# A change to a kernel

A Trainium2 kernel in raw Bass. Each change is traced through the code before it is run; then its result is given, and at the end why.

## The inputs

The reference program's inputs, by name, type and shape:

~~~text
x: float32 [32, 32, 512]
cond_128: float32 [32, 128]
fside_S_0: float32 [32]
L0_cond_weight: float32 [32, 8, 9]
L0_cond_c_weight: float32 [32, 128]
L0_ffn_w_gate: float32 [8, 170, 64]
L0_ffn_w_up: float32 [8, 170, 64]
L0_ffn_w_down: float32 [8, 64, 170]
L1_cond_W0: float32 [128, 128]
L1_cond_b0: float32 [128]
L1_cond_W1: float32 [128, 128]
L1_cond_b1: float32 [128]
L1_cond_W2: float32 [128, 8]
L1_cond_b2: float32 [8]
L1_cond_weight: float32 [8, 32, 32, 1]
L1_cond_bias_k: float32 [8, 32]
L1_ffn_gate_w: float32 [32, 512]
L1_ffn_expert_w: float32 [32, 512, 512]
L1_ffn_expert_b: float32 [32, 512]
~~~

## The kernel

This version passes the check below. Parts that the changes do not touch are left out, as marked.

~~~python
import concourse.bass as bass
from concourse import mybir
from contextlib import ExitStack
F32 = mybir.dt.float32
F32R = mybir.dt.float32r
BF16 = mybir.dt.bfloat16
I32 = mybir.dt.int32
U32 = mybir.dt.uint32
ALU = mybir.AluOpType
ACT = mybir.ActivationFunctionType
AX = mybir.AxisListType
P = 128
NB, CH, D = 32, 32, 512
TOK = NB * CH
NT = TOK // P
# ... lines 16 to 19 left out
OCT = 8
IN8, HID8, OUT8 = D // OCT, 170, D // OCT
OB = P // OCT
HC = -(-HID8 // OB)
HALF = TOK // 2
TPH = NT // 2
BW = HC * IN8
KC = 8
E = 32
DC = D // P
U = 8
NW = 2 * U
# ... lines 32 to 50 stand in the diff
    "nets": (("cond", NB), ("cwt", CH), ("w0", P), ("w1", P), ("w2", KC), ("b01", 2), ("rows", CH + KC)),
    "mix": (("perm", OCT * P // 2), ("wrep", CH * KC), ("bkr", KC)),
    "kept": (("cbf", CB_W // 2), ("gwt", DC * E), ("rec", NT * 2 * 4)),
}
NETS, MIX, KEPT = (sum(w for _, w in GROUPS[g]) for g in ("nets", "mix", "kept"))
def split(ap, group):
    out, at = [], 0
    for _, w in GROUPS[group]:
# ... lines 59 to 61 left out
def build_adaln_ffn(nc, a):
    ctx = ExitStack()
    with ctx:
# ... lines 65 to 67 left out
        r_tab = dram("r_tab", (2 * TOK, D), F32)
        r_tab_v = r_tab.rearrange("(p j k) d -> p j k d", j=NT, k=2)
        slots = dram("slots", ((CHUNKS + 1) * P * E, 4), I32)
        slots_v = slots.rearrange("(c p e) w -> c p e w", p=P, e=E)
# ... lines 72 to 77 left out
        def put(name, shape, dt, at):
            return nc.alloc_sbuf_tensor_at(name, shape, dt, offset=at)
        def own(name, shape, dt):
            n = 4 if dt != BF16 else 2
            for s in shape[1:]:
                n *= s
            return put(name, shape, dt, region(n))
        class Cursor:
            def __init__(self, at, size):
                self.at, self.end = at, at + size
            def put(self, name, shape, dt):
                n = 4 if dt != BF16 else 2
                for s in shape[1:]:
                    n *= s
                t = put(name, shape, dt, self.at)
                self.at += -(-n // 32) * 32
                assert self.at <= self.end, name
                return t
        MB = R * HC * P * 4
        YB = R * TOK * 4
# ... lines 98 to 135 left out
        prod = sw.put("prod", [P, CH, KC], F32)
        aggt = sw.put("aggt", [P, CH], F32)
        convt = put("convt", [P, 2, R, P], F32, r_yr)
        ex = Cursor(r_w, EARLY * DC * D * 4 + 2 * MB + 2 * YB + 2 * HC * HALF * 4 + HC * D * 4)
        wbuf = ex.put("wbuf", [P, NW, DC, D], F32)
# ... lines 141 to 147 stand in the diff
        cbf, gwt, rec = split(kept[:], "kept")
        cbf = cbf.bitcast(BF16)
        gwt = gwt.rearrange("p (c e) -> p c e", e=E)
# ... lines 151 to 158 stand in the diff
        attx = own("attx", [P, NT, KC], F32)
        aggb = own("aggb", [P, NT], F32)
        wsc = own("wsc", [P, 3], F32)
        thr = own("thr", [P, 3], F32)
        nthr = own("nthr", [P, 3], F32)
# ... lines 164 to 166 left out
        ix = own("ix", [P, 8], U32)
        oh = own("oh", [P, 2, E], F32)
        gap_th = own("gap_th", [P, 2], F32)
        gap, th = gap_th[:, 0:1], gap_th[:, 1:2]
        comb = own("comb", [P, NT, E], F32)
# ... lines 172 to 183 stand in the diff
        PG, PU = bank[2:4], bank[5:7]
        PD = (bank[4], bank[7])
        G, UU, DN = bank[0:2], bank[2:4], bank[5:7]
        BY, BT = bank[4], bank[7]
        EBB = (DN[0], G[1], UU[1], DN[1])
        XT, RS = bank[0:2], bank[2:4]
# ... lines 190 to 193 left out
        def sem(name):
            return ctx.enter_context(nc.semaphore(name))
        wc_in, cf_in, nets_in, mix_in, sel_in, kept_in, eb_in = (
            sem(s) for s in ("wc_in", "cf_in", "nets_in", "mix_in", "sel_in", "kept_in", "eb_in"))
        base_in = [sem(f"base_in{m}") for m in range(3)]
        XPG = (0, 1, 2, 4, 8)
# ... lines 200 to 206 stand in the diff
        att_mm, att_max, att_exp, att_done = (sem(s) for s in ("att_mm", "att_max", "att_exp", "att_done"))
        attx_mm, attx_done, mix_done = (sem(s) for s in ("attx_mm", "attx_done", "mix_done"))
        asum_done, scale_mm, thr_done, tern_done = (sem(s) for s in ("asum_done", "scale_mm", "thr_done", "tern_done"))
        pg_mm, pg_done, pu_mm, pu_done, pd_mm, pd_done = (sem(s) for s in ("pg_mm", "pg_done", "pu_mm", "pu_done", "pd_mm", "pd_done"))
        conv_mm, convt_done, y0hi_done, y0lo_done = (sem(s) for s in ("conv_mm", "convt_done", "y0hi_done", "y0lo_done"))
        g_mm, u_mm, silu_done, h_done, hhi_done, hlo_done = (sem(s) for s in ("g_mm", "u_mm", "silu_done", "h_done", "hhi_done", "hlo_done"))
        d_mm, acc_done = sem("d_mm"), sem("acc_done")
        y_mm, y_done, yt_mm, yt_done, lg_mm = (sem(s) for s in ("y_mm", "y_done", "yt_mm", "yt_done", "lg_mm"))
        y_stored = [sem(f"y_stored{i}") for i in range(2)]
        gap_done, th_done, choice_done, pos_mm, slots_done, combt_done, eb_mm, acc2_done = (
            sem(s) for s in ("gap_done", "th_done", "choice_done", "pos_mm", "slots_done", "combt_done", "eb_mm", "acc2_done"))
        recs_out = sem("recs_out")
# ... lines 219 to 236 stand in the diff
        def batches_by(i):
            return min(len(BATCHES), (i + 1) * len(BATCHES) // (TABLES - 1))
# ... lines 239 to 241 left out
        def _(sp):
# ... lines 243 to 250 left out
            sp.dma_start(kept[:], a["kept"]).then_inc(kept_in, 16)
            sp.dma_start(eb[:], a["eb"]).then_inc(eb_in, 16)
# ... lines 253 to 316 stand in the diff
        @block.gpsimd
        def _(pool):
            for g in range(NT):
                pool.wait_ge(y0hi_done, g + 1)
                nc.gpsimd.tensor_tensor(y0lo[:, :, P * g:P * (g + 1)], convt[:, g % 2], y0hi[:, :, P * g:P * (g + 1)].bitcast(F32), ALU.subtract).then_inc(y0lo_done, 1)
# ... lines 322 to 332 stand in the diff
                                            in_=rec[:, j, k], in_offset=None).then_inc(recs_out, 16)
# ... lines 334 to 372 stand in the diff
            act.dma_start(cf[:], a["cf"]).then_inc(cf_in, 16)
            for m in range(3):
# ... lines 375 to 377 left out
                nc.scalar.activation(mag[:], base[:, m], ACT.Abs, accum_out=asum[:, m:m + 1]).then_inc(asum_done, 1)
            for hm, bcol, h, hd in ((h1_mm, 0, h1, h1_done), (h2_mm, 1, h2, h2_done)):
                act.wait_ge(hm, 1)
                nc.scalar.activation(h[:], BY[:, NB * bcol:NB * (bcol + 1)], ACT.Gelu, bias=b01[:, bcol:bcol + 1]).then_inc(hd, 1)
                if bcol == 0:
                    act.wait_ge(cb_mm, 1)
                    for h_ in range(2):
                        nc.scalar.activation(cb[:].rearrange("p n c -> p (n c)")[:, 512 * h_:512 * (h_ + 1)], CBB[h_][:], ACT.Copy).then_inc(cb_done, 1)
            def conv_hi(g):
                act.wait_ge(convt_done, g + 1)
                nc.scalar.activation(y0hi[:, :, P * g:P * (g + 1)], convt[:, g % 2], ACT.Copy).then_inc(y0hi_done, 1)
# ... lines 389 to 394 left out
            def down_table(k):
                act.wait_ge(pd_mm, k + 1)
# ... lines 397 to 434 left out
            def combt_evac(half):
# ... lines 436 to 438 left out
                nc.scalar.activation(combT[:, TPH * half:TPH * (half + 1)].rearrange("e j t -> e (j t)"),
                                     (G[1], BY)[half][0:E, :], ACT.Copy).then_inc(combt_done, 1)
            def weight_tanh(j):
                act.wait_ge(gap_done, j + 1)
                nc.scalar.activation(th, gap, ACT.Tanh, scale=0.5).then_inc(th_done, 1)
            act.wait_ge(tern_done, 3)
            for half in range(2):
# ... lines 446 to 466 left out
                if half == 0:
                    weight_tanh(TPH - 2)
            combt_evac(0)
            weight_tanh(NT - 2)
            y_evac(NT - 1)
# ... lines 472 to 494 stand in the diff
            act.wait_ge(out_done, 16 * NT)
        @block.vector
        def _(dve):
            chain = [0]
            def link(*results):
                for ins in results:
                    chain[0] += 1
                    ins.then_inc(dve_chain, 1)
                dve.wait_ge(dve_chain, chain[0])
            dve.wait_ge(cf_in, 16)
            dve.wait_ge(ctx_mm, 1)
            nc.vector.tensor_tensor(diag[:], BT[0:NB, 0:CH].unsqueeze(1).to_broadcast([NB, NB, CH]),
                                    ident[0:NB, 0:NB].unsqueeze(2).to_broadcast([NB, NB, CH]), ALU.mult).then_inc(diag_done, 1)
            def scales(m0, m1):
                dve.wait_ge(scale_mm, min(m0 + 1, 2))
                link(nc.vector.tensor_scalar(wsc[:, m0:m1], BT[:, 32 + m0:32 + m1], 1.0 / (OCT * HID8 * IN8), None, ALU.mult))
                nc.vector.engine_nop().then_inc(thr_done, 1)
                link(nc.vector.tensor_scalar(thr[:, m0:m1], wsc[:, m0:m1], 0.5, None, ALU.mult),
                     nc.vector.tensor_scalar(nthr[:, m0:m1], wsc[:, m0:m1], -0.5, None, ALU.mult))
            def quantize(m):
                link(nc.vector.tensor_scalar(low[:], base[:, m], nthr[:, m:m + 1], None, ALU.is_lt))
                nc.vector.scalar_tensor_tensor(tern[:, m], base[:, m], thr[:, m:m + 1], low[:], ALU.is_gt, ALU.subtract).then_inc(tern_done, 1)
# ... lines 517 to 567 left out
            def hidden(n):
# ... lines 569 to 573 left out
                nc.vector.tensor_tensor(htmp[:, n % 2], UU[n % 2][:], stmp[:, n % 2], ALU.mult).then_inc(h_done, 1)
            def hid_lo(n):
                dve.wait_ge(hhi_done, n + 1)
                nc.vector.tensor_tensor(hlo[:, n % HC], htmp[:, n % 2], hhi[:, n % HC].bitcast(F32), ALU.subtract).then_inc(hlo_done, 1)
            def acc_evac(j):
                if j == 0:
                    dve.wait_ge(acc_in, 16)
                dve.wait_ge(d_mm, j + 1)
                nc.vector.scalar_tensor_tensor(acc[:, j], DN[j % 2][:], sud[:, 0:1], acc[:, j], ALU.mult, ALU.add).then_inc(acc_done, 1)
            def choose(j):
                dve.wait_ge(lg_mm, j + 1)
                link(nc.vector.max(mx[:], logit_bank(j)[:, 0:E]))
                nc.vector.tensor_tensor(gap, mx[:, 0:1], mx[:, 1:2], ALU.subtract).then_inc(gap_done, 1)
# ... lines 587 to 589 left out
                nc.vector.tensor_tensor(amat[:, j], oh[:, 0], oh[:, 1], ALU.add).then_inc(amat_done, 1)
            def weigh(j):
# ... lines 592 to 594 left out
                nc.vector.scalar_tensor_tensor(comb[:, j], oh[:, 1], rec[:, j, 1, 2:3].bitcast(F32), comb[:, j], ALU.mult, ALU.add).then_inc(choice_done, 1)
            def place(j):
                dve.wait_ge(pos_mm, j + 1)
                link(nc.vector.scalar_tensor_tensor(lg[:], position_bank(j)[:, E:2 * E], float(E), iota, ALU.mult, ALU.add))
                for k in range(2):
                    link(nc.vector.scalar_tensor_tensor(junk[:], iota, ix[:, k:k + 1], lg[:], ALU.is_equal, ALU.mult, accum_out=sidf[:, k:k + 1]))
                nc.vector.tensor_copy(sid[:, j], sidf[:]).then_inc(slots_done, 1)
                dve.wait_ge(slots_done, j + 1)
# ... lines 603 to 608 stand in the diff
                    n = half * HC + c
                    hidden(n)
# ... lines 611 to 614 left out
                    if half == 1:
# ... lines 616 to 618 left out
                            choose(TPH - 1)
                        if c == 6:
# ... lines 621 to 627 stand in the diff
                        choose(j - 2)
                        weigh(j - 2)
# ... lines 630 to 636 left out
            weigh(NT - 2)
            place(NT - 2)
# ... lines 639 to 710 stand in the diff
                nc.vector.tensor_tensor(acc[:, j], acc[:, j], parts[:, j, 1], ALU.add).then_inc(sum_done, 1)
        @block.tensor
        def _(pe):
            mm = nc.tensor.matmul
# ... lines 715 to 723 left out
            def table(k, m, banks, made, used):
# ... lines 725 to 729 left out
                v.then_inc(made, 1)
# ... lines 731 to 735 left out
            mm(BT[0:NB, 0:CH], ones[0:1, 0:NB], rows[0:1, 0:CH], start=False, stop=True).then_inc(ctx_mm, 1)
            mm(BY[:, 0:NB], w0s, cond, start=True, stop=True).then_inc(h1_mm, 1)
            for b in range(1, NPT):
                conv(0, b)
            def scale(m0, m1):
# ... lines 741 to 777 left out
            def hidden(n, half):
# ... lines 779 to 784 left out
                for banks, tab, used, made in ((G, mg, silu_done, g_mm), (UU, mu, h_done, u_mm)):
# ... lines 786 to 791 left out
                    v.then_inc(made, 1)
            def y(j):
# ... lines 794 to 796 left out
                mm(BY[:], bd[:, j], acc[:, j], start=True, stop=True).then_inc(y_mm, 1)
            def yt(j):
# ... lines 799 to 804 left out
            def logits(j):
# ... lines 806 to 813 left out
            def positions(j):
# ... lines 815 to 817 left out
                for t in range(j):
                    mm(position_bank(j)[:, E:2 * E], cbf[:, B_ONE:B_ONE + P], amat[:, t], start=(t == 0), stop=False)
                mm(position_bank(j)[:, E:2 * E], cbf[:, B_UP:B_UP + P], amat[:, j], start=(j == 0), stop=True).then_inc(pos_mm, 1)
            def bias(j):
                if j >= TPH:
# ... lines 823 to 829 stand in the diff
                        **({6: (positions, j - 2)} if t >= 2 else {})}
            def weights_across(half):
                pe.wait_ge(choice_done, (half + 1) * TPH)
                if half == 1:
# ... lines 834 to 837 left out
            def down(j):
                half, t = divmod(j, TPH)
                if j >= 2:
# ... lines 841 to 846 stand in the diff
                for c in range(HC):
                    if t == 0:
                        pe.wait_ge(hhi_done, half * HC + c + 1)
                        pe.wait_ge(hlo_done, half * HC + c + 1)
                    for part, h in enumerate((hhi, hlo)):
                        v = mm(DN[j % 2][:], h[:, c, P * t:P * (t + 1)], md[:, c], start=(c == 0 and part == 0), stop=(c == HC - 1 and part == 1))
                    if c == HC - 1:
                        v.then_inc(d_mm, 1)
# ... lines 855 to 857 left out
            for half in range(2):
# ... lines 859 to 870 left out
                pe.wait_ge(pd_done, OCT)
# ... lines 872 to 881 left out
            positions(NT - 1)
            weights_across(1)
            for j in range(2, TPH):
                bias(j)
# ... lines 886 to 943 stand in the diff
    x = i["x"]
    out = {}
    xp = np.zeros((R, CH, NB, QW), f)
# ... lines 947 to 990 left out
    S = np.zeros((OCT, OCT, OCT), f)
    S[0, 0, 0] = 1
    for n in range(1, OCT):
        S[0, n, n] = S[n, 0, n] = 1
        S[n, n, 0] = -1
# ... lines 996 to 1006 left out
    cf = np.zeros((P, CF_W), f)
    cf[:, C_ID:C_ID + P] = np.eye(P)
    cf[:, C_IO:C_IO + E] = np.arange(E)
    cf[:, C_MK:C_MK + NPT] = np.arange(P)[:, None] // CH == np.arange(NPT)
# ... lines 1011 to 1016 stand in the diff
    o["cbf"] = bf16_bits(cb)
    rec = np.zeros((P, NT, 2, 4), np.int32)
    tok = np.arange(TOK).reshape(NT, P).T
# ... lines 1020 to 1040 left out
~~~

## The check

Each version is built for the chip and then run in the instruction-level simulator with its race detector on. The run must end, and the outputs must be finite and agree with the reference within bounds. A version can fail by a data race, a semaphore race, a deadlock, NaN or inf, wrong values, a read of memory that it has not written, or a refusal by the build. The simulator fills memory that was never written with NaN and refuses most reads of bytes that still belong to an earlier tile.

## Change 1, to the kernel above

~~~diff
--- before.py
+++ after.py
@@ -32,19 +32,34 @@
 EARLY, MIDDLE = 3, 12
 LAG = 5
 XU = 2
-G0 = E // U
-PACE = 12
 CHUNKS = TOK // P
-XMAX = 16
-assert PACE >= U and G0 % 2 == 0 and 2 * TOK // P <= XMAX
+XMAX = 32
+assert 2 * TOK // P + E // 2 <= XMAX
 PADROW = 1 << 20
+NA, NQ, QUAD, PAIR = 16, 4, P // 4, P // 2
+FULL_A, EXTRA, FULL_B, PAIRS, QUADS = NQ, 1, NA - NQ, 4, 2
+TS = FULL_A + EXTRA + FULL_B + PAIRS + QUADS
+FIRST_B = FULL_A + EXTRA + FULL_B
+assert NA + 2 * PAIRS + 4 * QUADS == E and NA <= NW
+BIG = float(1 << 20)
+def groups(t):
+    if t == FULL_A:
+        return [(QUAD * q, QUAD, q, 1) for q in range(NQ)]
+    if t < FIRST_B:
+        return [(0, P, t - (t > FULL_A), 0)]
+    if t < FIRST_B + PAIRS:
+        return [(PAIR * q, PAIR, 2 * (t - FIRST_B) + q, 0) for q in range(2)]
+    return [(QUAD * q, QUAD, 2 * PAIRS + 4 * (t - FIRST_B - PAIRS) + q, 0) for q in range(4)]
+def released(b):
+    return max(t for t in range(FIRST_B) if any(g[2] == b for g in groups(t))) + 1
 C_ID = 0
 C_IO = C_ID + P
 C_MK = C_IO + E
 C_TRI = C_MK + NPT
 C_THR = C_TRI + E
 C_ONE = C_THR + CHUNKS
-CF_W = C_ONE + P
+C_PC = C_ONE + P
+CF_W = C_PC + 1
 B_UP, B_ONE = 0, P
 CB_W = 2 * P
 GROUPS = {
@@ -141,7 +156,15 @@
         yg = [ex.put(f"yg{i}", [P, D], F32) for i in range(U)]
         xT = [ex.put(f"xT{i}", [P, DC, P], F32) for i in range(2)]
         res = [ex.put(f"res{i}", [P, D], F32) for i in range(U)]
-        recs = ex.put("recs", [P, E + XU, 4], I32)
+        recs = ex.put("recs", [P, TS + XU, 4], I32)
+        counts = ex.put("counts", [E, 4], F32)
+        cnt, incl, excl, cap = (counts[:, i:i + 1] for i in range(4))
+        more = ex.put("more", [E, 1], F32)
+        before = ex.put("before", [E, XMAX], F32)
+        inside = ex.put("inside", [E, XMAX], F32)
+        lst = ex.put("lst", [1, 4 * XMAX + 1], F32)
+        todo = ex.put("todo", [1, 2 * XMAX + 1], I32)
+        order_b = ex.put("order_b", [1, E - NA], I32)
         parts = put("parts", [P, NT, 2, D], F32, r_w)
         cf = own("cf", [P, CF_W], F32)
         kept = own("kept", [P, KEPT], F32)
@@ -151,8 +174,6 @@
         rec = rec.bitcast(I32).rearrange("p (j k w) -> p j k w", k=2, w=4)
         eb = own("eb", [E, D], F32)
         bd = own("bd", [P, NT, P], F32)
-        src = own("src", [P, U], I32)
-        dst = own("dst", [P, U, 2], I32)
         amat = own("amat", [P, NT, E], BF16)
         att = own("att", [NB, KC], F32)
         sm = own("sm", [NB, 4], F32)
@@ -172,12 +193,14 @@
         junk = own("junk", [P, E], F32)
         sidf = own("sidf", [P, 2], F32)
         sid = own("sid", [P, NT, 2], I32)
-        counts = own("counts", [E, 2], F32)
-        cnt, incl = counts[:, 0:1], counts[:, 1:2]
-        more = own("more", [E, 1], F32)
-        before = own("before", [E, XMAX], F32)
-        lst = own("lst", [1, 2 * XMAX + 1 + XMAX], F32)
-        todo = own("todo", [1, 2 * XMAX + 1], I32)
+        keys = own("keys", [E, E], F32)
+        keyc = own("keyc", [E, 1], F32)
+        ranks = own("ranks", [E, 3], F32)
+        rank_a, rank_b, is_a = (ranks[:, i:i + 1] for i in range(3))
+        at_rank = own("at_rank", [E, E], F32)
+        below = own("below", [E, E], F32)
+        taken = own("taken", [E, E], F32)
+        order_a = own("order_a", [1, NA], I32)
         bank = [ctx.enter_context(nc.psum_tensor(f"bank{i}", [P, 512], F32)) for i in range(8)]
         CONV = bank[0:2]
         CBB = bank[2:4]
@@ -200,7 +223,7 @@
         xp_in = [sem(f"xp_in{g}") for g in range(len(XPG) - 1)]
         acc_in = sem("acc_in")
         pads_in = sem("pads_in")
-        w_in = [sem(f"w_in{u}") for u in range(U)]
+        w_in = [sem(f"w_in{b}") for b in range(NW)]
         dve_chain = sem("dve_chain")
         ctx_mm, diag_done, cb_mm, cb_done = (sem(s) for s in ("ctx_mm", "diag_done", "cb_mm", "cb_done"))
         h1_mm, h1_done, h2_mm, h2_done = (sem(s) for s in ("h1_mm", "h1_done", "h2_mm", "h2_done"))
@@ -219,18 +242,24 @@
         combt_mm, amat_done = sem("combt_mm"), sem("amat_done")
         cnt_mm, more_done, incl_mm, before_done, list_mm, todo_done = (
             sem(s) for s in ("cnt_mm", "more_done", "incl_mm", "before_done", "list_mm", "todo_done"))
-        recs_in, src_ready, dst_ready = sem("recs_in"), sem("src_ready"), sem("dst_ready")
+        RECS = (1, 2, FULL_A + EXTRA, FIRST_B, FIRST_B + PAIRS, TS)
+        recs_in = [sem(f"recs_in{g}") for g in range(len(RECS))]
+        hist_a_mm, rank_a_done, order_a_mm, order_a_done = (sem(s) for s in ("hist_a_mm", "rank_a_done", "order_a_mm", "order_a_done"))
+        rank_b_done, order_b_mm, order_b_done = (sem(s) for s in ("rank_b_done", "order_b_mm", "order_b_done"))
         further_in = [sem(f"further_in{u}") for u in range(XU)]
         yg_in = [sem(f"yg_in{b}") for b in range(U)]
         res_out = [sem(f"res_out{b}") for b in range(U)]
         part_in = [sem(f"part_in{j}") for j in range(NT)]
-        yg_zero, pool_steps = sem("yg_zero"), sem("pool_steps")
+        pool_steps = sem("pool_steps")
         xt_mm, xt_done, r_mm, res_done = (sem(s) for s in ("xt_mm", "xt_done", "r_mm", "res_done"))
         sum_done, out_done = sem("sum_done"), sem("out_done")
         ident = cf[:, C_ID:C_ID + P]
         iota = cf[:, C_IO:C_IO + E]
         bmask = cf[:, C_MK:C_MK + NPT]
         ones = cf[:, C_ONE:C_ONE + P]
+        def recs_group(t):
+            g = next(i for i, end in enumerate(RECS) if t < end)
+            return recs_in[g], 16 * sum(len(groups(i)) for i in range(RECS[g - 1] if g else 0, RECS[g]))
         block = ctx.enter_context(nc.Block())
         TABLES = 2 * OCT
         BATCHES = [(g, b) for g in range(2, NT) for b in range(NPT)]
@@ -253,64 +282,65 @@
             sp.dma_start(acc[:], a["x"].rearrange("(j p) d -> p j d", p=P)).then_inc(acc_in, 16)
             sp.dma_start(slots.rearrange("(c p e) w -> p c (e w)", p=P, e=E),
                          a["pads"].unsqueeze(1).to_broadcast([P, CHUNKS + 1, 4 * E])).then_inc(pads_in, 16)
-            def load_w(e, b, u):
-                sp.dma_start(wbuf[:, bass.ds(b, 1)].rearrange("p a c d -> p a (c d)"),
-                             a["w"][bass.ds(e, 1)].rearrange("a p c d -> p a (c d)")).then_inc(w_in[u], 16)
-            sp.wait_ge(pd_mm, OCT)
-            sp.wait_ge(mix_done, NT)
-            for t in range(EARLY):
-                load_w(t, t, t % U)
+            def load_w(e, b):
+                sp.dma_start(wbuf[:, b], a["w"][bass.ds(e, 1)].rearrange("a p c d -> p (a c) d")).then_inc(w_in[b], 16)
+            def chosen_a(r):
+                return sp.value_load(order_a[0:1, r:r + 1], min_val=0, max_val=E - 1)
+            def chosen_b(r):
+                return sp.value_load(order_b[0:1, r:r + 1], min_val=0, max_val=E - 1)
             def store_y(j):
                 sp.wait_ge(y_done, j + 1)
                 sp.dma_start(y_tab[P * j:P * (j + 1)], yv[:, j % 2]).then_inc(y_stored[j % 2], 16)
             for j in range(NT):
                 if j == TPH:
+                    sp.wait_ge(pd_mm, OCT)
+                    sp.wait_ge(mix_done, NT)
+                    sp.wait_ge(order_a_done, 1)
+                    for r in range(EARLY):
+                        load_w(chosen_a(r), r)
                     sp.wait_ge(u_mm, 2 * HC)
                     sp.wait_ge(g_mm, 2 * HC)
                 if TPH <= j < NT - 1:
-                    for t in range(EARLY, MIDDLE):
-                        if (t - EARLY) * (TPH - 1) // (MIDDLE - EARLY) == j - TPH:
-                            if t >= U:
-                                sp.wait_ge(w_in[t % U], 16)
-                            load_w(t, t, t % U)
+                    for r in range(EARLY, MIDDLE):
+                        if (r - EARLY) * (TPH - 1) // (MIDDLE - EARLY) == j - TPH:
+                            load_w(chosen_a(r), r)
                 store_y(j)
+            def load_recs(t, e, p0, w, c):
+                sp.dma_start(recs[p0:p0 + w, t], slots_v[c, 0:w, bass.ds(e, 1)].rearrange("p e w -> p (e w)")).then_inc(recs_group(t)[0], 16)
+            sp.wait_ge(d_mm, NT)
             sp.wait_ge(recs_out, 2 * NT * 16)
-            sp.dma_start(recs[:, 0:E], slots_v[0]).then_inc(recs_in, 16)
+            for t in range(FIRST_B):
+                for p0, w, r, c in groups(t):
+                    load_recs(t, chosen_a(r), p0, w, c)
             sp.wait_ge(yg_in[0], 16)
-            for t in range(MIDDLE, NW):
-                sp.wait_ge(r_mm, t - MIDDLE + 1)
-                sp.wait_ge(w_in[t % U], 16)
-                load_w(t, t, t % U)
+            for r in range(MIDDLE, NA):
+                load_w(chosen_a(r), r)
+            sp.wait_ge(order_b_done, 1)
+            for t in range(FIRST_B, TS):
+                for p0, w, r, c in groups(t):
+                    e = chosen_b(r)
+                    load_recs(t, e, p0, w, c)
+            for r in range(E - NA):
+                e = chosen_b(r)
+                sp.wait_ge(w_in[r], 16)
+                sp.wait_ge(r_mm, released(r))
+                load_w(e, r)
             def load_further(e, c, u):
-                sp.dma_start(recs[:, E + u], slots_v[bass.ds(c, 1), :, bass.ds(e, 1), :].rearrange("c p e w -> (c p) (e w)")).then_inc(further_in[u], 16)
+                sp.dma_start(recs[:, TS + u], slots_v[bass.ds(c, 1), :, bass.ds(e, 1), :].rearrange("c p e w -> (c p) (e w)")).then_inc(further_in[u], 16)
             sp.wait_ge(todo_done, 1)
-            bodies = sp.value_load(todo[0:1, 2 * XMAX:2 * XMAX + 1], min_val=0, max_val=XMAX // XU - 1)
-            further = []
-            for u in range(XU):
-                e = sp.value_load(todo[0:1, u:u + 1], min_val=0, max_val=E - 1)
-                c = sp.value_load(todo[0:1, XMAX + u:XMAX + u + 1], min_val=0, max_val=CHUNKS)
-                load_further(e, c, u)
-                further.append(e)
-            with sp.Fori(1, G0 - 1) as g:
-                for u in range(U):
-                    sp.wait_ge(r_mm, g * PACE + (u * PACE // U - PACE // 2))
-                    sp.wait_ge(w_in[u], g * 16 + 16)
-                    load_w(g * U + (U + u), (g + 1) % 2 * U + u, u)
-            for u in range(XU):
-                sp.wait_ge(r_mm, (G0 - 1) * PACE + u * PACE // U - PACE // 2)
-                sp.wait_ge(w_in[u], 16 * G0)
-                load_w(further[u], u, u)
+            bodies = sp.value_load(todo[0:1, 2 * XMAX:2 * XMAX + 1], min_val=0, max_val=XMAX // XU)
             with sp.If(bodies > 0):
                 with sp.Fori(1, bodies + 1) as g:
                     for u in range(XU):
-                        e = sp.value_load(todo[0:1, bass.ds(g * XU + u, 1)], min_val=0, max_val=E - 1)
-                        c = sp.value_load(todo[0:1, bass.ds(g * XU + (u + XMAX), 1)], min_val=0, max_val=CHUNKS)
-                        sp.wait_ge(dst_ready, g * XU + (E + u - XU + 1))
+                        e = sp.value_load(todo[0:1, bass.ds(g * XU + (u - XU), 1)], min_val=0, max_val=E - 1)
+                        c = sp.value_load(todo[0:1, bass.ds(g * XU + (u + XMAX - XU), 1)], min_val=0, max_val=CHUNKS)
+                        sp.wait_ge(res_out[u], g * 16 + 16 * (len(range(u, TS, U)) - 1))
                         load_further(e, c, u)
-                        sp.wait_ge(r_mm, g * XU + (E + u - XU + 1))
-                        load_w(e, u, u)
+                        sp.wait_ge(w_in[u], g * 16 + 16)
+                        sp.wait_ge(r_mm, g * XU + (TS + u - 2 * XU + 1))
+                        load_w(e, u)
             for b in range(U):
-                static = len(range(b, E + XU, U))
+                static = len(range(b, TS, U))
                 sp.wait_ge(res_out[b], bodies * 16 + 16 * static if b < XU else 16 * static)
             for j in range(NT):
                 sp.dma_start(parts[:, j], r_tab_v[:, j]).then_inc(part_in[j], 16)
@@ -322,11 +352,6 @@
             pool.wait_ge(pads_in, 16)
             pool.wait_ge(kept_in, 16)
             for j in range(NT):
-                if j == NT - 2:
-                    pool.wait_ge(d_mm, NT)
-                    for b in range(U):
-                        nc.gpsimd.memset(yg[b][:], 0.0).then_inc(yg_zero, 1)
-                    pool.wait_ge(yg_zero, U)
                 pool.wait_ge(slots_done, j + 1)
                 for k in range(2):
                     pool.indirect_dma_start(out=slots, out_offset=bass.IndirectOffsetOnAxis(ap=sid[:, j, k:k + 1], axis=0),
@@ -334,39 +359,38 @@
             for i in range(2):
                 pool.wait_ge(y_stored[i], NT // 2 * 16)
             last_token, last_row = pool.to_reg(TOK - 1), pool.to_reg(2 * TOK - 1)
-            def gather(t, b):
-                pool.wait_ge(src_ready, t + 1)
+            def gather(n, b, slot):
                 pool.sem_inc(pool_steps, 1)
                 pool.indirect_dma_start(out=yg[b][:], out_offset=None, in_=y_tab,
-                                        in_offset=bass.IndirectOffsetOnAxis(ap=src[:, b:b + 1].bitcast(U32), axis=0),
+                                        in_offset=bass.IndirectOffsetOnAxis(ap=recs[:, slot, 0:1].bitcast(U32), axis=0),
                                         bounds_check=last_token, oob_is_err=False).then_inc(yg_in[b], 16)
-            def scatter(t, b):
+            def scatter(t, b, slot):
                 pool.wait_ge(res_done, t + 1)
                 pool.sem_inc(pool_steps, 1)
-                pool.indirect_dma_start(out=r_tab, out_offset=bass.IndirectOffsetOnAxis(ap=dst[:, b, 0:1].bitcast(U32), axis=0),
+                pool.indirect_dma_start(out=r_tab, out_offset=bass.IndirectOffsetOnAxis(ap=recs[:, slot, 1:2].bitcast(U32), axis=0),
                                         in_=res[b][:], in_offset=None,
                                         bounds_check=last_row, oob_is_err=False).then_inc(res_out[b], 16)
-            for t in range(U):
-                gather(t, t)
+            pool.wait_ge(d_mm, NT)
+            for t in range(TS):
+                landed, count = recs_group(t)
+                pool.wait_ge(landed, count)
+                if t >= U:
+                    pool.wait_ge(xt_mm, t - U + 1)
+                gather(t, t % U, t)
                 if t >= LAG:
-                    scatter(t - LAG, t - LAG)
-            with pool.Fori(1, G0) as g:
-                for u in range(U):
-                    gather(g * U + u, u)
-                    scatter(g * U + (u - LAG), (u - LAG) % U)
-            for u in range(XU):
-                gather(E + u, u)
-                scatter(E + u - LAG, (u - LAG) % U)
-            for t in range(E + XU - LAG, E + XU):
-                scatter(t, t % U)
+                    scatter(t - LAG, (t - LAG) % U, t - LAG)
+            for t in range(TS - LAG, TS):
+                scatter(t, t % U, t)
             pool.wait_ge(todo_done, 1)
-            bodies = pool.value_load(todo[0:1, 2 * XMAX:2 * XMAX + 1], min_val=0, max_val=XMAX // XU - 1)
+            bodies = pool.value_load(todo[0:1, 2 * XMAX:2 * XMAX + 1], min_val=0, max_val=XMAX // XU)
             with pool.If(bodies > 0):
                 with pool.Fori(1, bodies + 1) as g:
                     for u in range(XU):
-                        gather(g * XU + (E + u), u)
+                        pool.wait_ge(further_in[u], g * 16)
+                        pool.wait_ge(xt_mm, g * XU + (TS + u - 2 * XU + 1))
+                        gather(g, u, TS + u)
                     for u in range(XU):
-                        scatter(g * XU + (E + u), u)
+                        scatter(g * XU + (TS + u - XU), u, TS + u)
         @block.scalar
         def _(act):
             act.dma_start(nets[:], a["nets"]).then_inc(nets_in, 16)
@@ -472,23 +496,23 @@
             yt_evac(NT - 1)
             weight_tanh(NT - 1)
             combt_evac(1)
-            def evac(t, b):
-                act.wait_ge(dst_ready, t + 1)
+            def evac(t, b, slot, bank_):
                 act.wait_ge(r_mm, t + 1)
-                nc.scalar.activation(res[b][:], RS[b % 2][:], ACT.Copy, scale=dst[:, b, 1:2].bitcast(F32)).then_inc(res_done, 1)
-            for t in range(U):
-                evac(t, t)
-            with act.Fori(1, G0) as g:
-                for u in range(U):
-                    evac(g * U + u, u)
-            for u in range(XU):
-                evac(E + u, u)
+                nc.scalar.activation(res[b][:], bank_[:], ACT.Copy, scale=recs[:, slot, 2:3].bitcast(F32)).then_inc(res_done, 1)
+            for t in range(TS):
+                landed, count = recs_group(t)
+                act.wait_ge(landed, count)
+                if t >= U:
+                    act.wait_ge(res_out[t % U], 16 * (t // U))
+                evac(t, t % U, t, RS[t % 2])
             act.wait_ge(todo_done, 1)
-            bodies = act.value_load(todo[0:1, 2 * XMAX:2 * XMAX + 1], min_val=0, max_val=XMAX // XU - 1)
+            bodies = act.value_load(todo[0:1, 2 * XMAX:2 * XMAX + 1], min_val=0, max_val=XMAX // XU)
             with act.If(bodies > 0):
                 with act.Fori(1, bodies + 1) as g:
                     for u in range(XU):
-                        evac(g * XU + (E + u), u)
+                        act.wait_ge(further_in[u], g * 16)
+                        act.wait_ge(res_out[u], g * 16 + 16 * (len(range(u, TS, U)) - 1))
+                        evac(g * XU + (TS + u - XU), u, TS + u, RS[(TS + u) % 2])
             for j in range(NT):
                 act.wait_ge(sum_done, j + 1)
                 act.dma_start(a["out"][P * j:P * (j + 1)], acc[:, j]).then_inc(out_done, 16)
@@ -603,6 +627,22 @@
             def add_bias(j):
                 dve.wait_ge(eb_mm, j + 1)
                 nc.vector.tensor_tensor(acc[:, j], acc[:, j], EBB[j % TPH][:], ALU.add).then_inc(acc2_done, 1)
+            def key(hist):
+                link(nc.vector.scalar_tensor_tensor(keys[:], hist, float(E), iota[0:E], ALU.mult, ALU.subtract))
+            def rank(into):
+                link(nc.vector.scalar_tensor_tensor(junk[0:E], keys[:], 1.0, ident[0:E, 0:E], ALU.mult, ALU.mult, accum_out=keyc[:]))
+                link(nc.vector.tensor_scalar(junk[0:E], keys[:], keyc[:], 0.0, ALU.is_gt, ALU.add, accum_out=into))
+            def rank_first():
+                dve.wait_ge(hist_a_mm, 1)
+                key(DN[1][0:E, 0:E])
+                rank(rank_a)
+                nc.vector.tensor_scalar(at_rank[:], iota[0:E], rank_a, None, ALU.is_equal).then_inc(rank_a_done, 1)
+                nc.vector.tensor_scalar(below[:], keys[:], keyc[:], None, ALU.is_lt).then_inc(rank_a_done, 1)
+            def order_first():
+                dve.wait_ge(order_a_mm, 1)
+                nc.vector.tensor_scalar(taken[:], DN[1][0:E, 3 * E:4 * E], float(NA), BIG, ALU.is_lt, ALU.mult).then_inc(dve_chain, 1)
+                chain[0] += 1
+                nc.vector.tensor_copy(order_a[:], DN[1][0:1, 2 * E:2 * E + NA]).then_inc(order_a_done, 1)
             dve.wait_ge(kept_in, 16)
             for half in range(2):
                 for c in range(HC):
@@ -621,7 +661,11 @@
                             weigh(TPH - 1)
                         if c == 8:
                             place(TPH - 1)
+                        if c == 9:
+                            rank_first()
                 hid_lo(half * HC + HC - 1)
+                if half == 1:
+                    order_first()
                 for t in range(TPH):
                     j = half * TPH + t
                     if t >= 2:
@@ -639,72 +683,63 @@
             choose(NT - 1)
             weigh(NT - 1)
             place(NT - 1)
-            for j in range(TPH):
+            for j in range(NT):
                 add_bias(j)
-            dve.wait_ge(recs_in, 16)
-            nc.vector.tensor_copy(src[:], recs[:, 0:U, 0]).then_inc(src_ready, U)
-            nc.vector.tensor_copy(dst[:], recs[:, 0:U, 1:3]).then_inc(dst_ready, U)
-            for j in range(TPH, NT):
-                add_bias(j)
-            def xt_evac(i, u, first=False):
+            def xt_evac(i, half_):
                 dve.wait_ge(xt_mm, i + 1)
-                if not first:
+                if not isinstance(i, int) or i >= 2:
                     dve.wait_ge(r_mm, i - 1)
-                nc.vector.tensor_copy(xT[u % 2][:].rearrange("p c t -> p (c t)"), XT[u % 2][:]).then_inc(xt_done, 1)
-            def take_src(r, u):
-                nc.vector.tensor_copy(src[:, u:u + 1], recs[:, bass.ds(r, 1), 0]).then_inc(src_ready, 1)
-            def take_dst(r, u, scattered=None):
-                if scattered is not None:
-                    dve.wait_ge(res_out[u], scattered)
-                nc.vector.tensor_copy(dst[:, u], recs[:, bass.ds(r, 1), 1:3].rearrange("p a w -> p (a w)")).then_inc(dst_ready, 1)
-            xt_evac(0, 0, True)
-            take_src(U, 0)
-            xt_evac(1, 1, True)
-            take_src(U + 1, 1)
+                nc.vector.tensor_copy(xT[half_][:].rearrange("p c t -> p (c t)"), XT[half_][:]).then_inc(xt_done, 1)
+            xt_evac(0, 0)
+            xt_evac(1, 1)
             dve.wait_ge(cnt_mm, 1)
-            link(nc.vector.tensor_copy(cnt, BY[0:E, 0:1]))
-            nc.vector.tensor_scalar(junk[0:E, 0:8], cf[0:E, C_THR:C_THR + 8], cnt, 0.0, ALU.is_lt, ALU.add, accum_out=more[:]).then_inc(more_done, 1)
+            link(nc.vector.scalar_tensor_tensor(junk[0:E], BY[0:E, 0:E], 1.0, ident[0:E, 0:E], ALU.mult, ALU.mult, accum_out=cnt))
+            key(BY[0:E, 0:E])
+            link(nc.vector.tensor_tensor(keys[:], keys[:], taken[:], ALU.subtract))
+            rank(rank_b)
+            nc.vector.tensor_scalar(at_rank[:], iota[0:E], rank_b, None, ALU.is_equal).then_inc(rank_b_done, 1)
+            link(nc.vector.tensor_scalar(is_a, rank_a, float(NA), None, ALU.is_lt))
+            link(nc.vector.tensor_scalar(cap, rank_a, float(NQ), float(QUAD), ALU.is_lt, ALU.mult))
+            link(nc.vector.scalar_tensor_tensor(cap, is_a, float(P - QUAD), cap, ALU.mult, ALU.add))
+            link(nc.vector.tensor_scalar(excl, rank_b, float(2 * PAIRS), float(PAIR - QUAD), ALU.is_lt, ALU.mult))
+            link(nc.vector.tensor_tensor(cap, cap, excl, ALU.add))
+            link(nc.vector.tensor_scalar(cap, cap, float(QUAD), None, ALU.add))
+            link(nc.vector.tensor_scalar(junk[0:E, 0:8], cf[0:E, C_THR:C_THR + 8], cnt, 0.0, ALU.is_lt, ALU.add, accum_out=more[:]))
+            link(nc.vector.tensor_tensor(more[:], more[:], is_a, ALU.subtract))
+            link(nc.vector.tensor_tensor(cap, cap, cnt, ALU.is_lt))
+            link(nc.vector.scalar_tensor_tensor(more[:], more[:], 1.0, cap, ALU.add, ALU.mult))
+            nc.vector.engine_nop().then_inc(more_done, 1)
+            dve.wait_ge(order_b_mm, 1)
+            nc.vector.tensor_copy(order_b[:], BY[0:1, 2 * E:2 * E + E - NA]).then_inc(order_b_done, 1)
             dve.wait_ge(incl_mm, 1)
-            link(nc.vector.tensor_copy(incl, BY[0:E, 0:1]))
-            nc.vector.tensor_scalar(before[:], iota[0:E, 0:XMAX], incl, None, ALU.is_ge).then_inc(before_done, 1)
+            link(nc.vector.tensor_copy(incl, BY[0:E, 4 * E:4 * E + 1]))
+            link(nc.vector.tensor_tensor(excl, incl, more[:], ALU.subtract),
+                 nc.vector.tensor_scalar(before[:], iota[0:E, 0:XMAX], incl, None, ALU.is_ge))
+            link(nc.vector.scalar_tensor_tensor(inside[:], iota[0:E, 0:XMAX], excl, before[:], ALU.is_ge, ALU.subtract))
+            nc.vector.engine_nop().then_inc(before_done, 1)
+            xt_evac(2, 0)
             dve.wait_ge(list_mm, 1)
-            ends = lst[:, 2 * XMAX + 1:]
-            link(nc.vector.tensor_copy(lst[:, 0:2 * XMAX + 1], BY[0:1, 0:2 * XMAX + 1]))
+            ends = lst[:, 3 * XMAX + 1:]
+            link(nc.vector.tensor_copy(lst[:, 0:3 * XMAX + 1], BY[0:1, 5 * E:5 * E + 3 * XMAX + 1]))
             link(nc.vector.tensor_scalar(ends, lst[:, 0:XMAX], float(E), None, ALU.is_ge))
             link(nc.vector.tensor_tensor(lst[:, 0:XMAX], lst[:, 0:XMAX], ends, ALU.subtract))
-            link(nc.vector.scalar_tensor_tensor(lst[:, XMAX:2 * XMAX], iota[0:1, 0:XMAX], 1.0, lst[:, XMAX:2 * XMAX], ALU.add, ALU.subtract))
+            link(nc.vector.tensor_tensor(lst[:, XMAX:2 * XMAX], iota[0:1, 0:XMAX], lst[:, XMAX:2 * XMAX], ALU.subtract))
+            link(nc.vector.tensor_tensor(lst[:, XMAX:2 * XMAX], lst[:, XMAX:2 * XMAX], lst[:, 2 * XMAX:3 * XMAX], ALU.add))
             link(nc.vector.scalar_tensor_tensor(junk[0:1, 0:XMAX], ends, float(CHUNKS), lst[:, XMAX:2 * XMAX], ALU.mult, ALU.max))
-            link(nc.vector.tensor_copy(lst[:, XMAX:2 * XMAX], junk[0:1, 0:XMAX]))
-            link(nc.vector.tensor_scalar(junk[0:1, 0:XMAX // XU - 1], cf[0:1, C_IO + XU:C_IO + XMAX:XU], lst[:, 2 * XMAX:2 * XMAX + 1], 0.0, ALU.is_lt, ALU.add,
+            link(nc.vector.tensor_scalar(lst[:, XMAX:2 * XMAX], junk[0:1, 0:XMAX], float(CHUNKS), None, ALU.min))
+            link(nc.vector.tensor_scalar(junk[0:1, 0:XMAX // XU], cf[0:1, C_IO:C_IO + XMAX:XU], lst[:, 3 * XMAX:3 * XMAX + 1], 0.0, ALU.is_lt, ALU.add,
                                          accum_out=lg[0:1, 0:1]))
             nc.vector.tensor_copy(todo[:, 2 * XMAX:2 * XMAX + 1], lg[0:1, 0:1]).then_inc(dve_chain, 1)
             chain[0] += 1
             link(nc.vector.tensor_copy(todo[:, 0:2 * XMAX], lst[:, 0:2 * XMAX]))
             nc.vector.engine_nop().then_inc(todo_done, 1)
-            for t in range(2, U):
-                xt_evac(t, t)
-                take_src(U + t, t)
-            with dve.Fori(1, G0 - 1) as g:
-                for u in range(U):
-                    xt_evac(g * U + u, u)
-                    take_src(g * U + (U + u), u)
-                    take_dst(g * U + u, u, g * 16)
-            for t in range(E - U, E + XU):
-                u = t % U
-                xt_evac(t, u)
-                if t + U < E + XU:
-                    dve.wait_ge(further_in[u], 16)
-                    take_src(t + U, u)
-                take_dst(t, u, 16 * (t // U))
-            bodies = dve.value_load(todo[0:1, 2 * XMAX:2 * XMAX + 1], min_val=0, max_val=XMAX // XU - 1)
+            for t in range(3, TS):
+                xt_evac(t, t % 2)
+            bodies = dve.value_load(todo[0:1, 2 * XMAX:2 * XMAX + 1], min_val=0, max_val=XMAX // XU)
             with dve.If(bodies > 0):
                 with dve.Fori(1, bodies + 1) as g:
                     for u in range(XU):
-                        dve.wait_ge(further_in[u], g * 16 + 16)
-                        take_src(E + u, u)
-                    for u in range(XU):
-                        xt_evac(g * XU + (E + u), u)
-                        take_dst(E + u, u, g * 16 + 16 * (E // U))
+                        xt_evac(g * XU + (TS + u - XU), (TS + u) % 2)
             for j in range(NT):
                 dve.wait_ge(part_in[j], 16)
                 link(nc.vector.tensor_tensor(acc[:, j], acc[:, j], parts[:, j, 0], ALU.add))
@@ -823,7 +858,17 @@
                     pe.wait_ge(acc2_done, j - TPH + 1)
                 mm(EBB[j % TPH][:], combT[:, j], eb[:], start=True, stop=True).then_inc(eb_mm, 1)
             L = TPH - 1
-            beside_hidden = {0: (y, L), 1: (positions, L - 1), 2: (yt, L), 4: (logits, L), 7: (positions, L)}
+            def hist(out, tiles, made):
+                for t in range(tiles):
+                    v = mm(out, cbf[:, B_ONE:B_ONE + E], amat[:, t], start=(t == 0), stop=(t == tiles - 1))
+                v.then_inc(made, 1)
+            def hist_first(j):
+                hist(DN[1][0:E, 0:E], TPH, hist_a_mm)
+            def order_first(j):
+                pe.wait_ge(rank_a_done, 2)
+                mm(DN[1][0:1, 2 * E:3 * E], cf[0:E, C_PC:C_PC + 1], at_rank[:], start=True, stop=True)
+                mm(DN[1][0:E, 3 * E:4 * E], ones[0:E, 0:E], below[:], start=True, stop=True).then_inc(order_a_mm, 1)
+            beside_hidden = {0: (y, L), 1: (positions, L - 1), 2: (yt, L), 4: (logits, L), 7: (positions, L), 8: (hist_first, L), 10: (order_first, L)}
             def beside_down(j):
                 t = j % TPH
                 return {**({1: (y, j - 1), 4: (yt, j - 1), 8: (logits, j - 1)} if t >= 1 else {}),
@@ -841,6 +886,8 @@
                     pe.wait_ge(acc_done, j - 1)
                 if j == TPH:
                     pe.wait_ge(slots_done, TPH)
+                if j == TPH + 1:
+                    pe.wait_ge(order_a_done, 1)
                 steps = beside_down(j)
                 if j == NT - 1:
                     steps[HC - 2] = (weights_across, 0)
@@ -886,58 +933,53 @@
             pe.wait_ge(combt_done, 2)
             for j in range(TPH, NT):
                 bias(j)
-            def transposes(t, n, b, first=False):
+            def transposes(t, n, b, half_):
                 pe.wait_ge(yg_in[b], n * 16)
-                if not first:
+                if not isinstance(t, int) or t >= 2:
                     pe.wait_ge(xt_done, t - 1)
                 for c in range(DC):
-                    v = nc.tensor.transpose(XT[b % 2][:, P * c:P * (c + 1)], yg[b][:, P * c:P * (c + 1)], ident)
+                    v = nc.tensor.transpose(XT[half_][:, P * c:P * (c + 1)], yg[b][:, P * c:P * (c + 1)], ident)
                 v.then_inc(xt_mm, 1)
-            def product(t, n, b, u, first=False):
+            def product(t, half_, parts_):
                 pe.wait_ge(xt_done, t + 1)
-                pe.wait_ge(w_in[u], n * 16)
-                if not first:
+                if not isinstance(t, int) or t >= 2:
                     pe.wait_ge(res_done, t - 1)
                 for c in range(DC):
-                    v = mm(RS[u % 2][:], xT[u % 2][:, c], wbuf[:, bass.ds(b, 1), c].rearrange("p a d -> p (a d)"), start=(c == 0), stop=(c == DC - 1))
+                    for p0, w, b, _ in parts_:
+                        v = mm(RS[half_][p0:p0 + w], xT[half_][:, c, p0:p0 + w], wbuf[:, b, c], start=(c == 0), stop=(c == DC - 1))
                 v.then_inc(r_mm, 1)
-            transposes(0, 1, 0, True)
+            def static_product(t):
+                for _, _, b, _ in groups(t):
+                    pe.wait_ge(w_in[b], 16 if t < FIRST_B else 32)
+                product(t, t % 2, groups(t))
+            transposes(0, 1, 0, 0)
             pe.wait_ge(acc2_done, NT)
-            for j in range(NT):
-                v = mm(BY[0:E, 0:1], amat[:, j], cbf[:, B_ONE:B_ONE + 1], start=(j == 0), stop=(j == NT - 1))
-            v.then_inc(cnt_mm, 1)
-            transposes(1, 1, 1, True)
-            product(0, 1, 0, 0, True)
+            hist(BY[0:E, 0:E], NT, cnt_mm)
+            transposes(1, 1, 1, 1)
+            static_product(0)
+            pe.wait_ge(rank_b_done, 1)
+            mm(BY[0:1, 2 * E:3 * E], cf[0:E, C_PC:C_PC + 1], at_rank[:], start=True, stop=True).then_inc(order_b_mm, 1)
             pe.wait_ge(more_done, 1)
-            mm(BY[0:E, 0:1], cf[0:E, C_TRI:C_TRI + E], more[:], start=True, stop=True).then_inc(incl_mm, 1)
+            mm(BY[0:E, 4 * E:4 * E + 1], cf[0:E, C_TRI:C_TRI + E], more[:], start=True, stop=True).then_inc(incl_mm, 1)
+            transposes(2, 1, 2, 0)
+            static_product(1)
             pe.wait_ge(before_done, 1)
-            mm(BY[0:1, 0:XMAX], ones[0:E, 0:1], before[:], start=True, stop=True)
-            mm(BY[0:1, XMAX:2 * XMAX], more[:], before[:], start=True, stop=True)
-            mm(BY[0:1, 2 * XMAX:2 * XMAX + 1], more[:], ones[0:E, 0:1], start=True, stop=True).then_inc(list_mm, 1)
-            for t in range(2, U):
-                transposes(t, 1, t)
-                product(t - 1, 1, t - 1, t - 1, t - 1 < 2)
-            transposes(U, 2, 0)
-            product(U - 1, 1, U - 1, U - 1)
-            with pe.Fori(1, G0) as g:
-                for u in range(U):
-                    if u < U - 1:
-                        transposes(g * U + (u + 1), g + 1, u + 1)
-                    else:
-                        transposes(g * U + U, g + 2, 0)
-                    product(g * U + u, g + 1, g % 2 * U + u, u)
-            for u in range(XU):
-                if u < XU - 1:
-                    transposes(E + u + 1, G0 + 1, u + 1)
-                product(E + u, G0 + 1, u, u)
+            for i, (left, right) in enumerate(((ones[0:E, 0:1], before[:]), (more[:], before[:]), (is_a, inside[:]), (more[:], ones[0:E, 0:1]))):
+                v = mm(BY[0:1, 5 * E + XMAX * i:5 * E + XMAX * i + (XMAX if i < 3 else 1)], left, right, start=True, stop=True)
+            v.then_inc(list_mm, 1)
+            for t in range(3, TS):
+                transposes(t, t // U + 1, t % U, t % 2)
+                static_product(t - 1)
+            static_product(TS - 1)
             pe.wait_ge(todo_done, 1)
-            bodies = pe.value_load(todo[0:1, 2 * XMAX:2 * XMAX + 1], min_val=0, max_val=XMAX // XU - 1)
+            bodies = pe.value_load(todo[0:1, 2 * XMAX:2 * XMAX + 1], min_val=0, max_val=XMAX // XU)
             with pe.If(bodies > 0):
                 with pe.Fori(1, bodies + 1) as g:
                     for u in range(XU):
-                        transposes(g * XU + (E + u), g + (G0 + 1), u)
+                        transposes(g * XU + (TS + u - XU), g + len(range(u, TS, U)), u, (TS + u) % 2)
                     for u in range(XU):
-                        product(g * XU + (E + u), g + (G0 + 1), u, u)
+                        pe.wait_ge(w_in[u], g * 16 + 32)
+                        product(g * XU + (TS + u - XU), (TS + u) % 2, [(0, P, u, 0)])
 def layouts(i):
     import numpy as np
     f = np.float32
@@ -1011,6 +1053,7 @@
     cf[0:E, C_TRI:C_TRI + E] = np.triu(np.ones((E, E)))
     cf[:, C_THR:C_THR + 8] = np.append(np.arange(1, CHUNKS) * P, 2 * TOK)
     cf[:, C_ONE:C_ONE + P] = 1
+    cf[:, C_PC] = np.arange(P)
     out["cf"] = cf
     cb = np.ones((P, CB_W), f)
     cb[:, B_UP:B_UP + P] = np.triu(np.ones((P, P)), 1)
~~~

### Trace

1. Hunks in order.
- Constants: NA=16, NQ=4, QUAD=32, PAIR=64, TS=4+1+12+4+2=23, FIRST_B=17, XMAX=32; `groups`, `released`; new column C_PC.
- `recs` in `ex` becomes [TS+XU], and `ex` gains counts, more, before, inside, lst, todo, order_b; `src` and `dst` go; keys, keyc, ranks, at_rank, below, taken, order_a are added.
- Semaphores: w_in per slot (16), six recs_in groups, rank and order semaphores; yg_zero, src_ready and dst_ready go.
- SP: weights chosen through order_a/order_b, per-group record loads, new further loop.
- Pool: the yg memset is removed; gather and scatter take offsets from recs.
- ACT: the evac scale comes from recs. DVE: rank_first, order_first, new capacity and list arithmetic.
- PE: hist, order matmuls in DN[1] and BY, partition-sliced products. Host: cf[:, C_PC].

2. Tile table. t=0..3: expert rank t, 128 rows. t=4: four quadrants, ranks 0..3, chunk 1. t=5..16: ranks 4..15. t=17..20: pairs, b-ranks 0..7. t=21,22: quadrants, b-ranks 8..15. `released(0..3)`=5, `released(r)`=r+2 for r≥4, so `released(15)`=17. RECS=(1,2,5,17,21,23) gives counts 16, 16, 96, 192, 128, 128; each waiter asks for the full group count, so no partial count can meet it.

3. Removed block. It held `pool.wait_ge(d_mm, NT)`, the eight `nc.gpsimd.memset(yg[b][:], 0.0)` and `pool.wait_ge(yg_zero, U)`. The d_mm wait returns before the gather loop; the memset does not return. The only writer of yg left in the printed lines is the gather with `bounds_check=last_token, oob_is_err=False`.

4. Does that gather fill all 128 rows? `slots` is first filled from `a["pads"]` for every chunk, row and expert. The contents of pads are left out, but `PADROW = 1 << 20`, the bounds check at TOK-1=1023 and the old zeroing point to out-of-range indices whose rows are skipped. There are 2·1024=2048 records over 32 experts, mean 64. First use of yg[0..7] is t=0..7. Tiles 0..3 take the four largest experts of the first half; each is full only with at least 128 tokens. Tile 4 takes rows 0..31 of chunk 1, full only if all four top experts hold 160 or more. Tiles 5..7 take ranks 4..6. Filling all eight needs 4·160+3·128=1024 records in seven experts, which is possible only for very skewed routing. Pad rows on a first use are close to certain.

5. What do the skipped rows hold? yg comes from `ex = Cursor(r_w, ...)`, whose span covers `2 * MB + 2 * YB + 2 * HC * HALF * 4 + HC * D * 4`, the areas of mg, mu, y0hi/y0lo, hhi/hlo and md. The need for `d_mm, NT` before the first yg write confirms the overlay. `nc.tensor.transpose(XT[half_][:, P * c:P * (c + 1)], yg[b][:, P * c:P * (c + 1)], ident)` reads all 128 partitions of yg[b]. The skipped rows still hold an earlier tensor's bytes. The simulator refuses such a read, if its check covers these rows, at `transposes(0, 1, 0, 0)` if the top expert has fewer than 128 tokens and otherwise likely by t=4. If it let the read through, pad rows would be dropped again by the scatter's bounds check, but any never-written bytes would carry NaN through the transpose.

6. Faults earlier in time? DN[1] in hidden half 1. `hist_first` at c=8 writes DN[1][0:32, 0:32]. The last reader is acc_evac(3); PE's y(3) at c=0 reads acc[:, 3], and its wait (lines 794 to 796) is left out. amat[:, 0..3] is covered by positions(3) at c=7, whose wait is also left out. Whether logit_bank or position_bank alias DN[1] is not printed. DVE reads after `dve.wait_ge(hist_a_mm, 1)`; PE's order_first writes after `pe.wait_ge(rank_a_done, 2)`, which follows the linked `key`. The two start=True matmuls use disjoint columns 64..95 and 96..127 and accumulate nothing; per the Trainium skill, PSUM — Partial Sum Buffer, the first flag clears bits and not data. down(5) waits `order_a_done`, raised by the last DVE read of the bank; `taken` ran just before it on the same FIFO queue with only a dve_chain increment, a possible detector complaint but not a certain one.

7. Cycle at c=8..10? PE reaches step 10 and waits rank_a_done 2. DVE runs rank_first at c=9 after hidden(HC+9), which needs g_mm/u_mm of n=20, and hist_a_mm from step 8. Whether the step precedes or follows hidden(c) on PE, both are issued before step 10. HC=ceil(170/16)=11, so c=10 exists, and the chain completes.

8. Weight loads on SP. At j=4, slots 0..2 wait pd_mm, mix_done and order_a_done; slots 3..11 follow `u_mm`/`g_mm` at 22; slots 12..15 follow `d_mm, NT` and `yg_in[0], 16`. The old per-load r_mm wait goes; d_mm=8 covers the md and h areas. Second loads wait `w_in[r], 16` and `r_mm, released(r)`; PE waits 16 for t<17 and 32 after. A second load cannot be issued before the last PE wait on 16 has passed, because r_mm follows that product.

9. recs lies in `ex`; its loads follow `sp.wait_ge(d_mm, NT)` and `recs_out` at 256. counts, more, before, inside, lst, todo and order_b are written by DVE after add_bias(7), long after acc_evac(7). `excl` is written before it is read, and `cap` likewise.

10. Gather, evac, scatter. t=8: `xt_mm, 1` frees yg[0]; t=22: `xt_mm, 15` frees yg[6]; the PE count is `t // U + 1`, 3 at t=22. evac(8) waits res_out[0]=16 from scatter(0), issued after gather(5). gather(17) waits order_b, which among the products needs static_product(0) only. Further loop, g=1, u=0: len(range(0,23,8))=3, res_out 48, w_in 32 then 48, yg_in 64, xt_mm 20 against last use t=16, r_mm 20 against slot 0's last product t=17. All of these are reachable and sufficient.

11. Sliced products. The output starts at p0 in {0,32,64,96}, with K=128; the Trainium skill, TensorE: Matmul & The Clock Gate, allows column tiles at those starts. Groups sit in different quadrants of one bank, so their start flags are independent. BY columns: 0..31, 64..95, 128, 160..256; the incl matmul may write BY while DVE copies order_b from partition 0 of the same bank. PE's incl waits `more_done`, and DVE raises it and then reads `BY[0:1, 2 * E:...]` after only `order_b_mm`. That is a possible bank conflict, but it comes after `transposes(0)`.

12. Build. SP makes about 16+20+16+16 `value_load` calls; whether registers run out depends on builder behaviour, and the Trainium skill does not say. SBUF grows by under 2 KiB, and the span of `ex` cannot be formed because R is left out.

13. Ranking. The read of unwritten yg rows (steps 4, 5) occurs on every schedule once a pad row exists, at the first transposes, ahead of the BY conflict of step 11. A build refusal over registers or cursor space is possible but not shown. The forecast is a refused read of bytes belonging to an earlier tile.

Verdict before the run: it reads memory that it has not written, or goes out of bounds (chance of passing: 7 in 100).

### Result

The version failed with a data race.

~~~text
PsumBankConflict: PSUM bank conflict (core 0): DVE READ(bank4) and the earlier PE WRITE(bank4) both use PSUM bank 4, partitions 0-31, and nothing orders them: the earlier instruction is PE instruction #842 and engine DVE is only synchronized with PE instructions through #841.
Prior Instruction I-3840 :  PE Matmult wait:S[more_done]>=1 out=[dt.float32@bank4_set+128:[[512, 32], [1, 1]]] in=[dt.float32@more_100_set:[[1, 32], [1, 1]], dt.float32@cf_107_set+164:[[333, 32], [1, 32]]] start_tensor_calc=True stop_tensor_calc=True tile_size=(32, 32) tile_position=(0, 0)  update:S[incl_mm]++1
Current Instruction I-2603 : DVE TensorCopy wait:S[order_b_mm]>=1 out=[dt.int32@order_b_105_set:[[16, 1], [1, 16]]] in=[dt.float32@bank4_set+64:[[512, 1], [1, 16]]]  update:S[order_b_done]++1
Prior Instruction Traceback:
  File
~~~

## Trying a fix

Step 11 found this: bank4 is BY, PE #842 (I-3840) is the incl matmul behind more_done, and DVE I-2603 is the order_b copy behind order_b_mm. PE must also wait for order_b_done, raised by that copy; the later BY writes already wait for before_done.

~~~diff
--- before.py
+++ after.py
@@ -961,4 +961,5 @@
             mm(BY[0:1, 2 * E:3 * E], cf[0:E, C_PC:C_PC + 1], at_rank[:], start=True, stop=True).then_inc(order_b_mm, 1)
             pe.wait_ge(more_done, 1)
+            pe.wait_ge(order_b_done, 1)
             mm(BY[0:E, 4 * E:4 * E + 1], cf[0:E, C_TRI:C_TRI + E], more[:], start=True, stop=True).then_inc(incl_mm, 1)
             transposes(2, 1, 2, 0)
~~~

The incl matmul now starts after DVE has read BY for order_b. No cycle arises: the copy needs only order_b_mm, which PE raises earlier, and more_done precedes it on DVE. The skipped yg rows of step 5 remain a risk, but the first two transposes were issued ahead of this fault, and those rows likely hold finite hidden values. Untested further loop and list arithmetic carry the remaining risk. Chance of passing: 77 in 100.

The patched version passed the check.

The pass confirms that the named pair was the fault, and that no other fault stops the check; the patched version was not run on a chip. The added wait cures the fault: the incl matmul now starts after the copy has read BY. It gives up the overlap of that copy with the incl matmul and with the PE work queued behind it. Copying `order_b` earlier on DVE and waiting for `order_b_done` before the `engine_nop` that raises `more_done` would also do. The forecast's remark that the skipped `yg` rows likely hold finite hidden values guesses at left-out lines, and the pass does not prove it.

## Why change 1 failed

The Trainium skill, PSUM — Partial Sum Buffer, has the deciding rule: two engines must not use one bank and 32-partition quadrant at once, even at disjoint columns. Before the change the only BY read between the cnt matmuls and the incl matmul was the `link`ed `cnt` copy, complete before `more_done`. On a chip an overlap would do harm: that page reports error 1004 and wrong read data, here expert indices (not run).

The trace in hindsight. Step 11 named the exact pair but called it "a possible bank conflict". The printed waits make it certain that nothing orders the pair: `more_done` precedes the copy, and PE has no `order_b_done` wait.

Step 13 ranked above it the claim of step 5, "The simulator refuses such a read". That assumed skipped pad rows, although step 4 admitted that the contents of pads are left out, and assumed that the refusal covers these rows. A fault resting wholly on printed lines should have ranked first.

Step 13 was also wrong to place that read ahead of the BY conflict whenever a pad row exists. Only `transposes(0, 1, 0, 0)` and `transposes(1, 1, 1, 1)` precede the incl matmul on PE, so a first pad row at t=2..4 would be read after it. The patched version restores no yg memset and passed, so neither the refusal nor a NaN from those rows appeared in the check. Whether the rows were skipped, and what they held, rests on left-out lines.

Step 10 miscounts: at g=1, u=0 the `xt_mm` and `r_mm` waits are 2+(23-4+1)=22, not 20. They remain sufficient.

To carry over. When a raw Bass change packs a new result into spare columns of a PSUM bank already in use, list every access of that bank and quadrant by PE, DVE and ACT in order. Check that any two accesses by different engines are ordered, directly or through other instructions. For a PE write after a read, the write or something earlier in PE's queue must wait on a semaphore that is raised only once the read is complete; one raised before the read orders nothing.
